# A change to a kernel

A Trainium2 kernel in raw Bass. Each change is traced through the code before it is run; then its result is given, and at the end why.

## The inputs

From the reference program:

~~~python
kernel_name = 'mk_decoder_preln_d1_seqx_r4_5abea3'
~~~

The reference program's inputs, by name, type and shape:

~~~text
x: float32 [32, 128, 512]
ctx_2048: float32 [32, 128, 512]
L0_attn_Wq: float32 [512, 512]
L0_attn_bq: float32 [512]
L0_attn_Wk: float32 [512, 512]
L0_attn_bk: float32 [512]
L0_attn_Wv: float32 [512, 512]
L0_attn_bv: float32 [512]
L0_attn_Wo: float32 [512, 512]
L0_attn_bo: float32 [512]
L0_xattn_wq: float32 [512, 512]
L0_xattn_bq: float32 [512]
L0_xattn_wkv: float32 [1024, 512]
L0_xattn_bkv: float32 [1024]
L0_xattn_wp: float32 [512, 512]
L0_xattn_bp: float32 [512]
L0_ffn_router_w: float32 [64, 512]
L0_ffn_w_gate: float32 [64, 512, 192]
L0_ffn_w_up: float32 [64, 512, 192]
L0_ffn_w_down: float32 [64, 192, 512]
~~~

## The kernel

This version passes the check below. Parts that the changes do not touch are left out, as marked.

~~~python
from contextlib import ExitStack
import numpy as np
import concourse.bass as bass
from concourse import mybir
F32 = mybir.dt.float32
F32R = mybir.dt.float32r
BF16 = mybir.dt.bfloat16
U32 = mybir.dt.uint32
ALU = mybir.AluOpType
ACT = mybir.ActivationFunctionType
AX_X = mybir.AxisListType.X
P = 128
B = 32
D = 512
KT = D // P
H = 16
DH = D // H
NG = 4
GH = H // NG
VW = DH + 1
E = 64
TOPK = 8
CAP = 128
F = 192
FP = F // 2
ROW = D + 2 * E
TOKENS = B * P
SLOTS = E * CAP
NOWHERE = 2 * SLOTS
SCALE = float(DH) ** -0.5
LN_EPS = 1e-5
ROUND = 1.5 * 2.0 ** 23
QMAX = 127.0
MASKED = -1e30
BIASES = ("q", "k", "v", "xk", "xv", "o")
NB = len(BIASES)
N_INIT = 9
BEGUN = 5
WITH_HI = 1 + 2 * KT
RING = 8
CROSS_BANK = (0, 4, 3, 1)
SELF_BANK = (2, 6, 0, 4)
def nth(ordinal, per, j):
    return (ordinal - 1) * per + j
def until(eng, semaphore, value):
    if not isinstance(value, int) or value > 0:
        eng.wait_ge(semaphore, value)
def apart(eng):
    eng.nop(nofuse=True)
def layer(nc, x, ctxT_in, qT_w, kT_w, vT_w, oT_w, xkT_w, xvT_w, xq_w, xp_w, biases, xbq, xbp, routerT,
          w_gate, w_up, w_down, cos_t, sin_t, ident_f, causal, prior, slot0, pick_t, bias_sel, out):
    routed = nc.dram_tensor("routed", (SLOTS, ROW), F32).ap()
    st = ExitStack()
    def sb(name, shape, dt=F32):
        return st.enter_context(nc.sbuf_tensor(name, shape, dt))
    def sem(name):
        return st.enter_context(nc.semaphore(name))
    with st:
        bank = st.enter_context(nc.psum_tensor("bank", [P, 8, 512], F32))
        def bank_bf16(b):
            return bank[:, b, :].bitcast(BF16)[:, 0:D]
        idf = sb("idf", [P, P])
        idb = sb("idb", [P, P], BF16)
        mask_add = sb("mask_add", [P, P], BF16)
        before = sb("before", [P, P], BF16)
# ... lines 66 to 86 left out
        xT_hi = sb("xT_hi", [P, KT, P], F32R)
        xT_lo = sb("xT_lo", [P, KT, P], F32R)
# ... lines 89 to 95 left out
        x3T = sb("x3T", [P, D])
        attT_hi = sb("attT_hi", [P, KT, P], F32R)
        attT_lo = sb("attT_lo", [P, KT, P], F32R)
        x1 = sb("x1", [P, D])
        cT_hi = sb("cT_hi", [P, KT, P], F32R)
        cT_lo = sb("cT_lo", [P, KT, P], F32R)
# ... lines 102 to 108 left out
        xatt = sb("xatt", [P, D])
# ... lines 110 to 112 left out
        row = sb("row", [P, ROW])
# ... lines 114 to 120 left out
        SMALL_AT = [0]
        def cols(n):
            SMALL_AT[0] += n
            return small[:, SMALL_AT[0] - n:SMALL_AT[0]]
# ... lines 125 to 128 left out
        sums = cols(H)
        xsums = cols(H)
        negmax = cols(H)
        l_max, e_sum, e_rs, t_sum, t_den, t_rd, t_f = (cols(1) for _ in range(7))
        top8 = router[:, 7, 0:TOPK]
        key8 = router[:, 7, 8:8 + TOPK]
# ... lines 135 to 159 left out
        d_ln = {k: sem(f"dve_ln_{k}") for k in ln}
        d_xT, d_rope, d_qT = sem("dve_xT"), sem("dve_rope"), sem("dve_qT")
        d_kbd = sem("dve_kbd")
        d_max, d_norm = sem("dve_max"), sem("dve_normed_probs")
        d_aT, d_x1 = sem("dve_attT"), sem("dve_x1")
        d_cqT = sem("dve_cqT")
        d_q8, d_xmax = sem("dve_quant_x"), sem("dve_xmax")
        d_xatt, d_o8, d_x2 = sem("dve_xatt"), sem("dve_quant_o"), sem("dve_x2")
        d_r1, d_r2 = sem("dve_route"), sem("dve_slots")
        g_pow = {k: sem(f"pool_rsqrt_{k}") for k in ln}
        g_cT = sem("pool_ctxT")
        g_x1b, g_tok = sem("pool_x1_bias"), sem("pool_token_number")
        weights_in = (("q", qT_w), ("k", kT_w), ("v", vT_w), ("xk", xkT_w), ("xv", xvT_w), ("o", oT_w))
        BY_DVE = 4
        STAGE = [probs, probsT] + [t[:, :, :, :].rearrange("p g j t -> p g (j t)") for t in (kbd, xkbd)]
        N_CONST = 12
        W = {}
        with ExitStack() as matrices:
            for name in ("q", "k", "v", "xk", "xv", "o"):
                W[name] = tuple(matrices.enter_context(nc.sbuf_tensor(f"w_{name}_{part}", [P, KT, D], F32R))
                                for part in ("hi", "lo"))
        w_gu, w_dn = [], []
        for k in range(RING):
            w_gu.append(sb(f"w_gate_up{k}", [P, 2, KT, F]))
            w_dn.append(sb(f"w_down{k}", [FP, 2, D]))
        tiles = [t[:, :, :, :].rearrange("p g j t -> p (g j t)") for t in (kbd, xkbd)] + \
                [t[:, :, :].rearrange("p g n -> p (g n)") for t in (probs, probsT)]
        rows = [tiles[k // 2][:, (k % 2) * 2 * D:][:, 0:D] for k in range(RING)]
        pair = [tiles[k // 2][:, (k % 2) * 2 * D:][:, D:D + 2] for k in range(RING)]
        share = [t[:, 1:2] for t in pair]
        rowsT = [x_in, x_res]
        gated = [xn[:, 0:F], xn2[:, 0:F]]
        hidden = [x3T[:, 0:F], xatt[:, 0:F]]
        hiddenT_hi = [sb(f"hiddenT_hi{k}", [FP, 2 * P], F32R) for k in range(2)]
        hiddenT_lo = [sb(f"hiddenT_lo{k}", [FP, 2 * P], F32R) for k in range(2)]
        matrix_tiles = [t[:, :, :].rearrange("p t n -> p (t n)")[0:FP, :]
                        for t in (xT_hi, xT_lo, attT_hi, attT_lo, cT_hi, cT_lo)]
        matrix_tiles += [sb(f"down_part{k}", [FP, D], F32R)[:, :] for k in range(2)]
        dn_hi = [matrix_tiles[0:2], matrix_tiles[2:4]]
        dn_lo = [matrix_tiles[4:6], matrix_tiles[6:8]]
        scaled_y = [x1, x2]
        token_of = [slots[:, 0:1], slots[:, 1:2]]
        s_ring = [sem(f"expert_weights_loaded{k}") for k in range(RING)]
        s_rows = [sem(f"expert_rows_loaded{k}") for k in range(RING)]
        s_added = sem("outputs_added")
        m_xT, m_gu, m_hT, m_down = sem("moe_rowsT"), sem("moe_gate_up"), sem("moe_hiddenT"), sem("moe_down")
        m_xTc, m_silu, m_hThi = sem("moe_rowsT_copied"), sem("moe_silu"), sem("moe_hiddenT_hi")
        m_dhi, m_dlo = sem("moe_down_hi"), sem("moe_down_lo")
        m_h, m_hTc, m_y = sem("moe_hidden"), sem("moe_hiddenT_copied"), sem("moe_scaled")
        gate_e = w_gate.rearrange("e (p t) f -> e p t f", t=KT)
        up_e = w_up.rearrange("e (p t) f -> e p t f", t=KT)
        down_e = w_down.rearrange("e (p u) h -> e p u h", u=2)
        routed_e = routed.rearrange("(e p) c -> e p c", p=CAP)
        def pair_of(e):
            return routed_e[e][:, bass.ds(e * 2 + D, 2)]
        def load_weights(e, k):
            nc.sync.dma_start(w_gu[k][:, 0, :, :], gate_e[e]).then_inc(s_ring[k], 16)
            nc.sync.dma_start(w_gu[k][:, 1, :, :], up_e[e]).then_inc(s_ring[k], 16)
            nc.sync.dma_start(w_dn[k][:, :, :], down_e[e]).then_inc(s_ring[k], 16)
        block = st.enter_context(nc.Block())
        @block.sync
        def _(sp):
            sp.dma_start(x_in[:, :], x[0]).then_inc(s_x_in, 16)
            for n, (name, src) in enumerate(weights_in + (("xq", xq_w), ("xp", xp_w))):
                if n == len(STAGE):
                    for dst, src_c in ((idf, ident_f), (cos_sb, cos_t), (sin_sb, sin_t), (slot_base, slot0),
                                       (pick, pick_t)):
                        sp.dma_start(dst[:, :], src_c).then_inc(s_const, 16)
                    for k, src_c in enumerate((causal, prior)):
                        sp.dma_start(x3T[:, k * P:(k + 1) * P], src_c).then_inc(s_const, 16)
                    sp.dma_start(xn2[0:2 * NB, :], biases).then_inc(s_const, 16)
                    sp.dma_start(roped[0:2 * NB, 0:NB * P], bias_sel).then_inc(s_const, 16)
                    sp.dma_start(xq_bs[:, :], xbq.rearrange("(g p) -> p g", p=P),
                                 allow_slow_non_contiguous=True).then_inc(s_const, 16)
                    sp.dma_start(xp_bias[:, :], xbp.unsqueeze(0).to_broadcast([P, D])).then_inc(s_const, 16)
                    sp.dma_start(router_w[:, :, :], routerT.rearrange("(t p) e -> p t e", p=P)).then_inc(s_const, 16)
                if n >= len(STAGE):
                    sp.wait_ge(s_lo_dve, n - len(STAGE) + 1)
                sp.dma_start(STAGE[n % 4][:, :, :], src.rearrange("(t p) n -> p t n", p=P)).then_inc(s_wload[n % 4], 16)
            def fill(quarter):
                n = E // 4
                sp.dma_start(routed.rearrange("(e p) c -> p e c", p=CAP)[:, quarter * n:(quarter + 1) * n, :],
                             empty_row[:, :].unsqueeze(1).to_broadcast([P, n, ROW])).then_inc(s_filled, 16)
            def body(cur, with_self, with_cross, last_x, filling=False):
                prev = cur - 1
                at = {k: (v if isinstance(v, int) else sp.snap(v)) for k, v in dict(
                    prev=prev, normed=nth(cur, 7, 7), x2=nth(prev, 2, 2), split=nth(prev, 2, 2), i=prev,
                    i_cross=cur - 2, i_next=cur).items()}
                if with_self:
                    until(sp, g_cT, at["split"])
                    sp.dma_start(ctx_sb[:, :].rearrange("p (t n) -> p t n", t=KT),
                                 ctxT_in[at["i"]].rearrange("(t p) n -> p t n", p=P)).then_inc(s_ctx, 16)
                    if filling:
                        fill(2)
                    if not last_x:
                        until(sp, d_ln["self"], at["normed"])
                        sp.dma_start(x_in[:, :], x[at["i_next"]]).then_inc(s_x_in, 16)
                    until(sp, d_x1, at["prev"])
                    sp.dma_start(x_res[:, :], x[at["i"]]).then_inc(s_x_res, 16)
                    if filling:
                        fill(3)
                if with_cross:
                    until(sp, d_x2, at["x2"])
                    sp.dma_start(out[at["i_cross"]], x2[:, :]).then_inc(s_x2_stored, 16)
            body(1, True, False, False)
            sp.wait_ge(s_init2, 2)
            fill(0)
            fill(1)
            sp.dma_start(out[B], empty_row[:, 0:D]).then_inc(s_filled, 16)
            body(2, True, True, False, filling=True)
            with sp.Fori(3, B) as cur:
                body(cur, True, True, False)
            body(B, True, True, True)
            sp.wait_ge(p_y, B)
# ... lines 274 to 278 left out
            def load_expert(n, e, k, first):
                if not first:
                    scaled = sp.snap(nth(n - RING, 2, 2))
                    until(sp, m_y, scaled)
                sp.dma_start(rows[k][:, :], routed_e[e][:, 0:D]).then_inc(s_rows[k], 16)
                sp.dma_start(pair[k][:, :], pair_of(e)).then_inc(s_rows[k], 16)
                if not first:
                    load_weights(e, k)
# ... lines 287 to 293 left out
        def _(pe):
            def turn(b, src, done):
                for t in range(KT):
                    last = pe.transpose(bank[:, b, t * P:(t + 1) * P], src[:, t * P:(t + 1) * P], idf[:, :])
                last.then_inc(done, 1)
            def turn_bf16(b, src, done):
                for t in range(KT):
                    last = pe.transpose(bank_bf16(b)[:, t * P:(t + 1) * P], src[:, t * P:(t + 1) * P], idb[:, :])
                last.then_inc(done, 1)
            def project(b, hi, lo, name, first=0, end=1 + 3 * KT):
                w_hi, w_lo = W[name]
                steps = [(bias_of[:, BIASES.index(name), :], bias_rows[:, :])]
                for t in range(KT):
                    steps += [(hi[:, t, :], w_hi[:, t, :]), (hi[:, t, :], w_lo[:, t, :])]
                steps += [(lo[:, t, :], w_hi[:, t, :]) for t in range(KT)]
                for k in range(first, end):
                    last = pe.matmul(bank[:, b, :], steps[k][0], steps[k][1], start=(k == 0),
                                     stop=(k == len(steps) - 1))
                return last
            def project_int8(b, src, w, done):
                for t in range(KT):
                    last = pe.matmul(bank[:, b, :], src[:, t, :], w[:, t, :], start=(t == 0), stop=(t == KT - 1))
                last.then_inc(done, 1)
            def scores(b, g, q, kb, causal_mask, done):
                last = pe.matmul(bank[:, b, :], q[:, g, :], kb[:, g, :, :].rearrange("p j t -> p (j t)"),
                                 start=True, stop=not causal_mask)
                if causal_mask:
                    last = pe.matmul(bank[:, b, :], idb[:, :], mask_add[:, :].unsqueeze(1).to_broadcast([P, GH, P]),
                                     start=False, stop=True)
                last.then_inc(done, 1)
            def turn_probs(b, g, done):
                for j in range(GH):
                    last = pe.transpose(bank[:, b, j * P:(j + 1) * P], probs[:, g, j * P:(j + 1) * P], idf[:, :])
                last.then_inc(done, 1)
            def weigh(b, g, vals, done):
                for j in range(GH):
                    h = g * GH + j
                    at = (h % 8) * VW
                    last = pe.matmul(bank[:, b, at:at + VW], probsT[:, g, j * P:(j + 1) * P], vals[:, h, :],
                                     start=True, stop=True)
                last.then_inc(done, 1)
            def weigh_turned(b, g):
                for j in range(GH):
                    h = g * GH + j
                    last = pe.matmul(bank[j * DH:(j + 1) * DH, b, g * P:(g + 1) * P], v_sb[:, h * DH:(h + 1) * DH],
                                     probsT[:, g, j * P:(j + 1) * P], start=True, stop=True)
                last.then_inc(p_pv, 1)
            def positions(m):
                until(pe, d_r1, nth(m, 11, 9))
                until(pe, d_r2, nth(m - 1, 6, 6))
                pe.matmul(bank[:, 0, E:2 * E], before[:, :], chosen[:, :], start=True, stop=False)
                pe.matmul(bank[:, 0, E:2 * E], ones_b[:, :], chosen_before[:, :], start=False,
                          stop=True).then_inc(p_pos, 1)
            def next_xT(ordinal):
                until(pe, d_ln["self"], nth(ordinal, 7, 7))
                until(pe, a_pT, nth(ordinal - 1, 4, 2))
                turn(6, xn, p_xT)
            def begin_queries(ordinal):
                until(pe, a_xT, ordinal)
                until(pe, a_xkbd, ordinal - 1)
                project(1, xT_hi, xT_lo, "q", end=WITH_HI)
            def end_queries(ordinal):
                until(pe, d_xT, ordinal)
                project(1, xT_hi, xT_lo, "q", first=WITH_HI)
            def body(cur, with_self, with_cross, with_before, last_x, then=None):
                prev = cur - 1
                if with_self:
                    project(2, xT_hi, xT_lo, "k").then_inc(p_qk, 1)
                    if then:
                        then()
                    project(6, xT_hi, xT_lo, "v").then_inc(p_v, 1)
                if with_before:
                    positions(prev - 1)
# ... lines 367 to 385 left out
                if with_self:
                    project(5, cT_hi, cT_lo, "xk", first=2 * BEGUN).then_inc(p_xk, 1)
                if with_self:
                    until(pe, d_rope, nth(cur, 4, 4))
# ... lines 390 to 418 left out
                if with_self:
                    turn(1, xk_sb, p_xkT)
                    scores(4, 3, qT, kbd, True, p_s)
                    project(3, cT_hi, cT_lo, "xv").then_inc(p_xv, 1)
                if with_cross:
                    until(pe, d_o8, nth(prev, 6, 6))
# ... lines 425 to 432 left out
                if with_self:
# ... lines 434 to 445 left out
                    until(pe, d_aT, cur)
                    project(4, attT_hi, attT_lo, "o").then_inc(p_y, 1)
                if with_cross:
                    until(pe, d_ln["ffn"], nth(prev, 7, 7))
# ... lines 450 to 452 left out
                if with_cross:
                    until(pe, a_x3T, prev)
                    for t in range(KT):
                        last = pe.matmul(bank[:, 0, 0:E], x3T[:, t * P:(t + 1) * P], router_w[:, t, :],
                                         start=(t == 0), stop=(t == KT - 1))
                    last.then_inc(p_log, 1)
            def turn_quantised_weights():
                for n, staged in enumerate((roped[:, :], rot[:, :])):
                    pe.wait_ge(s_wprep, n + 2)
                    if n == 1:
# ... lines 463 to 482 left out
            end_queries(1)
            body(1, True, False, False, False, turn_quantised_weights)
            body(2, True, True, False, False)
            with pe.Fori(3, B) as cur:
                body(cur, True, True, True, False)
            body(B, True, True, True, True)
            body(B + 1, False, True, True, True)
            positions(B)
            def turn_rows(n, k, use):
                until(pe, s_rows[k], use * 32)
                until(pe, m_xTc, n - 2)
                for t in range(KT):
                    last = pe.transpose(bank[:, k % 2, t * P:(t + 1) * P], rows[k][:, t:D:KT], idf[:, :])
                last.then_inc(m_xT, 1)
            def gate_up(n, k, use):
                until(pe, m_xTc, n)
                until(pe, s_ring[k], use * 48)
                until(pe, m_h, n - 2)
                for t in range(KT):
                    last = pe.matmul(bank[:, 2 + k % 2, 0:2 * F], rowsT[k % 2][:, t * P:(t + 1) * P],
                                     w_gu[k][:, :, t, :], start=(t == 0), stop=(t == KT - 1))
                last.then_inc(m_gu, 1)
            def down(n, k):
                until(pe, m_hTc, n)
                until(pe, m_dlo, n)
                until(pe, m_y, nth(n - 2, 2, 2))
                for u in range(2):
                    at = slice(u * P, (u + 1) * P)
                    for part, (lhsT, rhs) in enumerate(((hiddenT_hi, dn_hi), (hiddenT_hi, dn_lo), (hiddenT_lo, dn_hi))):
                        last = pe.matmul(bank[:, 6 + k % 2, :], lhsT[k % 2][:, at], rhs[k % 2][u],
                                         start=(u == 0 and part == 0), stop=(u == 1 and part == 2))
                last.then_inc(m_down, 1)
            def turn_hidden(n, k):
                until(pe, m_h, n)
                until(pe, m_hTc, n - 2)
                for u in range(2):
                    last = pe.transpose(bank[0:FP, 4 + k % 2, u * P:(u + 1) * P], hidden[k % 2][:, u:F:2], idf[:, :])
                last.then_inc(m_hT, 1)
            def step(n, k, j):
                if not isinstance(n, int) or n >= 3:
                    gate_up(n - 2, (k - 2) % RING, j + 1 if k >= 2 else j)
                if not isinstance(n, int) or n >= 4:
                    down(n - 3, (k - 3) % RING)
                turn_rows(n, k, j + 1)
                if not isinstance(n, int) or n >= 3:
                    turn_hidden(n - 2, (k - 2) % RING)
            for k in range(RING):
                step(k + 1, k, 0)
            with pe.Fori(1, E // RING) as j:
                for k in range(RING):
                    step(j * RING + (k + 1), k, j)
            for n in (E - 1, E):
                gate_up(n, (n - 1) % RING, E // RING)
                down(n - 1, (n - 2) % RING)
                turn_hidden(n, (n - 1) % RING)
            down(E, RING - 1)
        @block.scalar
        def _(act):
            def copy(dst, src, done):
                act.activation(dst, src, ACT.Copy).then_inc(done, 1)
            def spread_keys(b, kb, heads):
                for j in heads:
                    last = act.activation(kb[j * DH:(j + 1) * DH, :, j, :],
                                          bank[j * DH:(j + 1) * DH, b, :].rearrange("p (g t) -> p g t", g=NG), ACT.Copy)
                return last
            def exponentials(b, g, done, total=None):
                for j in range(GH):
                    h = g * GH + j
                    last = act.activation(probs[:, g, j * P:(j + 1) * P], bank[:, b, j * P:(j + 1) * P], ACT.Exp,
                                          bias=negmax[:, h:h + 1],
                                          **({"accum_out": total[:, h:h + 1]} if total is not None else {}))
                last.then_inc(done, 1)
            def flat(t):
                return t[:, :, :].rearrange("p t n -> p (t n)")
            def next_xT(ordinal):
                until(act, p_xT, ordinal)
                until(act, p_v, ordinal - 1)
                copy(flat(xT_hi), bank[:, 6, :], a_xT)
            def cross_exp(g, prev):
                until(act, d_xmax, nth(prev, 4, g + 1))
                until(act, p_pT, nth(prev, 4, 4))
                exponentials(CROSS_BANK[g], g, a_xexp)
            def copy_cross_probs(g, prev):
                until(act, p_xpT, nth(prev, 4, g + 1))
                until(act, p_pv, nth(prev, 4, 4))
                copy(probsT[:, g, :], bank[:, CROSS_BANK[g], :], a_xpT)
            def router_exp(m):
                until(act, d_r1, nth(m, 11, 1))
                act.activation(router[:, 0, :], bank[:, 0, 0:E], ACT.Exp, bias=l_max,
                               accum_out=e_sum).then_inc(a_rexp, 1)
            def body(cur, with_self, with_cross, with_before, last_x):
# ... lines 574 to 584 left out
                if with_cross:
                    until(act, p_cq, prev)
                    until(act, p_xkT, prev)
                    act.activation(cq[:, :], bank[:, 4, :], ACT.Copy, scale=x_s).then_inc(a_cq, 1)
                    until(act, p_cqT, prev)
                    until(act, s_x2_stored, (prev - 1) * 16)
# ... lines 591 to 617 left out
                if with_cross:
                    until(act, p_o8T, prev)
                    until(act, p_cq, prev)
                    copy(flat(xo8T), bank_bf16(5), a_o8T)
                if with_self:
                    until(act, p_xv, cur)
                    until(act, p_xpv, nth(prev, 4, 4))
                    copy(xv1[:, :, 0:DH], bank[:, 3, :].rearrange("p (h d) -> p h d", h=H), a_xv)
                    for g in range(NG):
                        until(act, p_pT, nth(cur, 4, g + 1))
                        if with_cross:
                            until(act, p_xpv, nth(prev, 4, 4))
                        copy(probsT[:, g, :], bank[:, SELF_BANK[g], :], a_pT)
                    if not last_x:
                        next_xT(cur + 1)
                if with_self:
                    until(act, p_pv, nth(cur, 4, 4))
                    until(act, p_y, prev)
                    copy(flat(attT_hi), bank[:, 3, :], a_aT)
                if with_cross:
                    until(act, p_x3T, prev)
                    copy(x3T[:, :], bank[:, 5, :], a_x3T)
            for n, (name, _) in enumerate(weights_in):
                act.wait_ge(s_wload[n % 4], 16 * (n // 4 + 1))
                act.activation(W[name][0][:, :, :], STAGE[n % 4][:, :, :], ACT.Copy).then_inc(s_hi, 1)
            next_xT(1)
            for n, dst in enumerate((xq_wT, xp_wT)):
                act.wait_ge(s_wT, n + 1)
                for t in range(KT):
                    last = act.activation(dst[:, t, :], bank_bf16(4 + t), ACT.Copy)
                last.then_inc(s_wTr, 1)
            act.wait_ge(s_wT, 3)
            act.activation(xp_row[:, :], bank[:, 3, :], ACT.Copy).then_inc(s_wTr, 1)
            act.wait_ge(s_wprep, 5)
            act.wait_ge(s_init, N_INIT)
            act.wait_ge(s_zeroed, 2)
            body(1, True, False, False, False)
            body(2, True, True, False, False)
            with act.Fori(3, B) as cur:
                body(cur, True, True, True, False)
            body(B, True, True, True, True)
            body(B + 1, False, True, True, True)
            router_exp(B)
            def copy_rows(n, k):
                until(act, m_xT, n)
                until(act, m_gu, n - 2)
                copy(rowsT[k % 2][:, :], bank[:, k % 2, :], m_xTc)
            def silu(n, k):
                until(act, m_gu, n)
                until(act, m_h, n - 2)
                act.activation(gated[k % 2], bank[:, 2 + k % 2, 0:F], ACT.Silu).then_inc(m_silu, 1)
            def down_hi(n, k, use):
                until(act, s_ring[k], use * 48)
                until(act, m_down, n - 2)
                for u in range(2):
                    last = act.activation(dn_hi[k % 2][u], w_dn[k][:, u, :], ACT.Copy)
                last.then_inc(m_dhi, 1)
            def hidden_hi(n, k):
                until(act, m_hT, n)
                copy(hiddenT_hi[k % 2][:, :], bank[0:FP, 4 + k % 2, 0:2 * P], m_hThi)
            def step(n, k, j):
                if not isinstance(n, int) or n >= 3:
                    silu(n - 2, (k - 2) % RING)
                    down_hi(n - 2, (k - 2) % RING, j + 1 if k >= 2 else j)
                copy_rows(n, k)
                if not isinstance(n, int) or n >= 3:
                    hidden_hi(n - 2, (k - 2) % RING)
            for k in range(RING):
                step(k + 1, k, 0)
            with act.Fori(1, E // RING) as j:
                for k in range(RING):
                    step(j * RING + (k + 1), k, j)
            for n in (E - 1, E):
                silu(n, (n - 1) % RING)
                down_hi(n, (n - 1) % RING, E // RING)
                hidden_hi(n, (n - 1) % RING)
        @block.vector
        def _(dve):
            def norm_start(kind, src, m):
                s, c = d_ln[kind], ln[kind]
                dve.bn_stats(c["stats"], src).then_inc(s, 1)
                until(dve, s, nth(m, 7, 1))
                apart(dve)
                dve.bn_aggr(c["mv"], c["stats"]).then_inc(s, 1)
                until(dve, s, nth(m, 7, 2))
                dve.tensor_scalar(c["v"], c["mv"][:, 1:2], LN_EPS, None, ALU.add).then_inc(s, 1)
            def norm_end(kind, src, dst, m):
                s, c = d_ln[kind], ln[kind]
                until(dve, g_pow[kind], m)
                dve.scalar_tensor_tensor(out=c["t"], in0=c["v"], scalar=c["r0"], in1=c["r0"], op0=ALU.mult,
                                         op1=ALU.mult).then_inc(s, 1)
                until(dve, s, nth(m, 7, 4))
                dve.tensor_scalar(c["u"], c["t"], -0.5, 1.5, ALU.mult, ALU.add).then_inc(s, 1)
                until(dve, s, nth(m, 7, 5))
                dve.tensor_tensor(c["r"], c["u"], c["r0"], ALU.mult).then_inc(s, 1)
                until(dve, s, nth(m, 7, 6))
                dve.tensor_scalar(dst, src, c["mv"][:, 0:1], c["r"], ALU.subtract, ALU.mult).then_inc(s, 1)
            def quantise(step, src, tmp, dst, amax, scale, rscale, s, m, free, free_value):
# ... lines 716 to 727 left out
                if step == 6:
                    until(dve, free, free_value)
                    dve.tensor_scalar(dst, tmp, ROUND, None, ALU.subtract).then_inc(s, 1)
            def quantise_x(step, m):
                quantise(step, xn2[:, :], xatt[:, :], xq8[:, :], x_amax, x_s, x_rs, d_q8, m, p_o8T, m - 1)
            def quantise_o(step, m):
                quantise(step, xatt[:, :], xn2[:, :], xo8[:, :], o_amax, o_s, o_rs, d_o8, m, p_q8T, m)
            def low_part(dst, b, hi, done):
                dve.tensor_tensor(dst[:, :, :].rearrange("p t n -> p (t n)"), bank[:, b, :],
                                  hi[:, :, :].rearrange("p t n -> p (t n)").bitcast(F32), ALU.subtract).then_inc(done, 1)
            def group_max(b, g, ready, value, done):
                until(dve, ready, value)
                dve.tensor_reduce(negmax[:, g * GH:(g + 1) * GH], bank[:, b, :].rearrange("p (j k) -> p j k", j=GH),
                                  AX_X, ALU.max, negate=True).then_inc(done, 1)
            def average(half_, b, dst, total, done, m, ready):
                until(dve, ready, nth(m, 4, 2 + 2 * half_))
                o = bank[:, b, 0:8 * VW].rearrange("p (h d) -> p h d", h=8)
                t = total[:, 8 * half_:8 * half_ + 8]
                dve.reciprocal(t, o[:, :, DH]).then_inc(done, 1)
                until(dve, done, nth(m, 4, 2 * half_ + 1))
                dve.tensor_tensor(dst[:, 256 * half_:256 * half_ + 256].rearrange("p (h d) -> p h d", h=8),
                                  o[:, :, 0:DH], t.unsqueeze(2).to_broadcast([P, 8, DH]),
                                  ALU.mult).then_inc(done, 1)
            def slot_candidates(m):
                m01, ok, at = (router[:, k, :] for k in (2, 3, 4))
                until(dve, p_pos, m)
                dve.scalar_tensor_tensor(out=ok, in0=bank[:, 0, E:2 * E], scalar=float(CAP), in1=m01,
                                         op0=ALU.is_lt, op1=ALU.mult).then_inc(d_r2, 1)
                dve.scalar_tensor_tensor(out=at, in0=bank[:, 0, E:2 * E], scalar=-1.0, in1=slot_base[:, :],
                                         op0=ALU.mult, op1=ALU.add).then_inc(d_r2, 1)
            def route_slots(m):
                s = d_r2
                ok, at, key = (router[:, k, :] for k in (3, 4, 5))
                until(dve, s, nth(m, 6, 2))
                dve.tensor_tensor(key, ok, at, ALU.mult).then_inc(s, 1)
                until(dve, s, nth(m, 6, 3))
                apart(dve)
                dve.max(key8, key).then_inc(s, 1)
                until(dve, s, nth(m, 6, 4))
                until(dve, s_scatter, nth(m - 1, 16 * TOPK, 16 * TOPK))
                dve.tensor_scalar(slots[:, :], key8, -1.0, float(NOWHERE), ALU.mult, ALU.add).then_inc(s, 1)
                dve.tensor_tensor(chosen_before[:, :], chosen_before[:, :], chosen[:, :], ALU.add).then_inc(s, 1)
            def next_xT(ordinal):
                until(dve, a_xT, ordinal)
                until(dve, p_v, ordinal - 1)
                low_part(xT_lo, 6, xT_hi, d_xT)
# ... lines 774 to 886 left out
            def norm_probs(g, cur):
                until(dve, a_exp, nth(cur, 4, g + 1))
                own = sums[:, g * GH:(g + 1) * GH]
                dve.reciprocal(own, own).then_inc(d_norm, 1)
                until(dve, d_norm, nth(cur, 8, 2 * g + 1))
                heads = probs[:, g, :].rearrange("p (j k) -> p j k", j=GH)
                dve.tensor_tensor(heads, heads, own.unsqueeze(2).to_broadcast([P, GH, P]), ALU.mult).then_inc(d_norm, 1)
            def self_max(g, cur, with_cross):
                if with_cross:
                    until(dve, a_xexp, nth(cur - 1, 4, g + 1))
                group_max(SELF_BANK[g], g, p_s, nth(cur, 4, g + 1), d_max)
            def route(step, m):
# ... lines 899 to 913 left out
                if step == 4:
                    until(dve, s, nth(m, 11, 5))
                    dve.tensor_scalar(t_den, t_sum, e_rs, 1e-20, ALU.mult, ALU.add).then_inc(s, 1)
                    dve.tensor_scalar(m01, left, 0.0, None, ALU.is_lt).then_inc(s, 1)
                if step == 5:
                    until(dve, s, nth(m, 11, 7))
# ... lines 920 to 933 left out
            def chained(instruction):
                chain[0] += 1
                instruction.then_inc(d_wchain, 1)
                dve.wait_ge(d_wchain, chain[0])
            for n, (name, _) in enumerate(weights_in[:BY_DVE]):
                hi, lo = W[name]
                dve.wait_ge(s_hi, n + 1)
# ... lines 941 to 945 left out
            chained(dve.tensor_tensor(lo_b, both, hi_b, ALU.subtract))
            chained(dve.tensor_scalar(lo_b, lo_b, pick[:, 1:2], None, ALU.mult))
            dve.scalar_tensor_tensor(out=bias_rows[:, :], in0=hi_b, scalar=pick[:, 0:1], in1=lo_b,
                                     op0=ALU.mult, op1=ALU.add).then_inc(s_wprep, 1)
            next_xT(1)
            dve.wait_ge(s_init, N_INIT)
            for n, (src, dst, ws) in enumerate(((STAGE[2], roped[:, :], xq_ws), (STAGE[3], rot, xp_ws))):
                whole = dst[:, :].bitcast(BF16).rearrange("p (g n) -> p g n", g=KT)
                am = rstep[:, 0:KT]
                rs = rstep[:, KT:2 * KT]
# ... lines 956 to 963 left out
                if n == 1:
                    dve.wait_ge(s_lo_pool, len(weights_in) - BY_DVE)
                dve.tensor_scalar(whole, src[:, :, :], ROUND, None, ALU.subtract).then_inc(s_wprep, 1)
            for g in range(KT):
                last = dve.tensor_scalar(xn2[:, g * P:(g + 1) * P], idf[:, :], xp_ws[:, g:g + 1], None, ALU.mult)
            last.then_inc(s_wprep, 1)
            dve.tensor_scalar(xq_ws[:, :], xq_ws[:, :], SCALE, None, ALU.mult)
            dve.tensor_scalar(xq_bs[:, :], xq_bs[:, :], SCALE, None, ALU.mult).then_inc(s_wprep, 1)
            dve.wait_ge(s_wprep, 5)
            dve.wait_ge(s_wT, 3)
            dve.wait_ge(s_zeroed, 2)
            body(1, True, False, False, False)
            body(2, True, True, False, False)
            with dve.Fori(3, B) as cur:
                body(cur, True, True, True, False)
            body(B, True, True, True, True)
            body(B + 1, False, True, True, True)
            for routing in range(1, 8):
                route(routing, B)
            slot_candidates(B)
            route_slots(B)
            def multiply(n, k):
                until(dve, m_silu, n)
                until(dve, m_hT, n - 2)
                dve.tensor_tensor(hidden[k % 2], bank[:, 2 + k % 2, F:2 * F], gated[k % 2],
                                  ALU.mult).then_inc(m_h, 1)
            def scale_output(n, k, use):
                until(dve, s_added, (n - 2) * 16)
                until(dve, s_rows[k], use * 32)
                dve.tensor_copy(token_of[k % 2], pair[k][:, 0:1]).then_inc(m_y, 1)
                until(dve, m_down, n)
                dve.tensor_scalar(scaled_y[k % 2][:, :], bank[:, 6 + k % 2, :], share[k], None,
                                  ALU.mult).then_inc(m_y, 1)
            def lo_parts(n, k):
                until(dve, m_dhi, n)
                until(dve, m_down, n - 2)
                for u in range(2):
                    last = dve.tensor_tensor(dn_lo[k % 2][u], w_dn[k][:, u, :], dn_hi[k % 2][u].bitcast(F32),
                                             ALU.subtract)
                last.then_inc(m_dlo, 1)
                until(dve, m_hThi, n)
                dve.tensor_tensor(hiddenT_lo[k % 2][:, :], bank[0:FP, 4 + k % 2, 0:2 * P],
                                  hiddenT_hi[k % 2][:, :].bitcast(F32), ALU.subtract).then_inc(m_hTc, 1)
            def step(n, k, j):
                if not isinstance(n, int) or n >= 2:
                    multiply(n - 1, (k - 1) % RING)
                    lo_parts(n - 1, (k - 1) % RING)
                if not isinstance(n, int) or n >= 3:
                    scale_output(n - 2, (k - 2) % RING, j + 1 if k >= 2 else j)
            for k in range(RING):
                step(k + 1, k, 0)
            with dve.Fori(1, E // RING) as j:
                for k in range(RING):
                    step(j * RING + (k + 1), k, j)
            multiply(E, RING - 1)
            lo_parts(E, RING - 1)
            scale_output(E - 1, RING - 2, E // RING)
            scale_output(E, RING - 1, E // RING)
        @block.gpsimd
        def _(pool):
            def rsqrt(kind, m):
                c = ln[kind]
                until(pool, d_ln[kind], nth(m, 7, 3))
                pool.tensor_tensor(c["r0"], c["v"], half[:, :], ALU.pow).then_inc(g_pow[kind], 1)
            def scatter(m):
                until(pool, d_r2, nth(m, 6, 5))
                until(pool, g_tok, m)
                apart(pool)
                for k in range(TOPK):
                    pool.indirect_dma_start(routed, bass.IndirectOffsetOnAxis(ap=slots[:, k:k + 1], axis=0),
                                            row[:, :], None, bounds_check=SLOTS - 1,
                                            oob_is_err=False).then_inc(s_scatter, 16)
            def number_tokens(m):
                until(pool, s_scatter, nth(m - 1, 16 * TOPK, 16 * TOPK))
                apart(pool)
                pool.tensor_scalar(row[:, D:ROW:2], row[:, D:ROW:2], float(P), None, ALU.add).then_inc(g_tok, 1)
            def body(cur, with_self, with_cross, with_before, last_x):
                prev = cur - 1
                if with_self:
                    until(pool, s_ctx, cur * 16)
                    until(pool, p_xv, prev)
                    apart(pool)
                    pool.tensor_copy(cT_hi[:, :, :].rearrange("p t n -> p (t n)"), ctx_sb[:, :]).then_inc(g_cT, 1)
                if with_cross:
                    rsqrt("cross", prev)
                if with_self:
                    until(pool, g_cT, nth(cur, 2, 1))
                    pool.tensor_tensor(cT_lo[:, :, :].rearrange("p t n -> p (t n)"), ctx_sb[:, :],
                                       cT_hi[:, :, :].rearrange("p t n -> p (t n)").bitcast(F32),
                                       ALU.subtract).then_inc(g_cT, 1)
                if with_cross:
                    until(pool, d_ln["cross"], nth(prev, 7, 7))
                    pool.tensor_tensor(x1[:, :], x1[:, :], xp_bias[:, :], ALU.add).then_inc(g_x1b, 1)
                if with_self and not last_x:
                    rsqrt("self", cur + 1)
                if with_before:
# ... lines 1060 to 1077 left out
            for n in range(BY_DVE, len(weights_in)):
                hi, lo = W[weights_in[n][0]]
                pool.wait_ge(s_hi, n + 1)
                pool.tensor_tensor(lo[:, :, :], STAGE[n % 4][:, :, :], hi[:, :, :].bitcast(F32),
                                   ALU.subtract).then_inc(s_lo_pool, 1)
            for n, kb in enumerate((kbd, xkbd)):
                pool.wait_ge(s_wprep, n + 2)
                pool.memset(kb[:, :, :, :], 0.0).then_inc(s_zeroed, 1)
            pool.iota(row[:, D:ROW:2], pattern=[[0, E]], base=-P, channel_multiplier=1,
                      allow_small_or_imprecise_dtypes=True).then_inc(s_init2, 1)
            pool.wait_ge(s_init2, 3)
            body(1, True, False, False, False)
            body(2, True, True, False, False)
            pool.wait_ge(s_filled, 16 * 5)
            with pool.Fori(3, B) as cur:
                body(cur, True, True, True, False)
            body(B, True, True, True, True)
            body(B + 1, False, True, True, True)
            scatter(B)
            pool.wait_ge(s_scatter, 16 * TOPK * B)
            def add_output(n, k):
                until(pool, m_y, nth(n, 2, 2))
                until(pool, s_added, (n - 1) * 16)
                apart(pool)
                pool.indirect_dma_start(out.rearrange("b p d -> (b p) d"),
                                        bass.IndirectOffsetOnAxis(ap=token_of[k % 2], axis=0),
                                        scaled_y[k % 2][:, :], None, bounds_check=TOKENS + P - 1,
                                        oob_is_err=True, compute_op=ALU.add).then_inc(s_added, 16)
            for k in range(RING):
                add_output(k + 1, k)
            with pool.Fori(1, E // RING) as j:
                for k in range(RING):
                    add_output(j * RING + (k + 1), k)
            pool.wait_ge(s_added, 16 * E)
def tables():
    theta = np.float32(10000.0) ** (np.float32(-2.0) * np.arange(DH // 2, dtype=np.float32) / np.float32(DH))
    ang = np.arange(1, P + 1, dtype=np.float32)[:, None] * theta[None, :].astype(np.float32)
    cos, sin = np.cos(ang), np.sin(ang)
    p = np.arange(P)
    of_bias = np.arange(2 * NB)[:, None] // 2 == np.arange(NB)[None, :]
    return {
        "cos_t": np.concatenate([cos, cos], 1).astype(np.float32),
        "sin_t": np.concatenate([-sin, sin], 1).astype(np.float32),
        "pick_t": (np.arange(2 * NB)[:, None] % 2 == np.arange(2)[None, :]).astype(np.float32),
        "bias_sel": np.repeat(of_bias.astype(np.float32), P, axis=1),
        "ident_f": np.eye(P, dtype=np.float32),
        "causal": np.where(p[None, :] > p[:, None], MASKED, 0.0).astype(np.float32),
        "prior": (p[:, None] < p[None, :]).astype(np.float32),
        "slot0": np.tile(np.float32(NOWHERE) - CAP * np.arange(E, dtype=np.float32), (P, 1)).astype(np.float32),
    }
def kernel(**inputs):
    from concourse import bacc
    from concourse.bass_utils import run_bass_kernel_spmd
    a = {k: np.asarray(v) for k, v in inputs.items()}
    wkv, bkv = a["L0_xattn_wkv"], a["L0_xattn_bkv"]
    arrays = {
        "x": a["x"], "ctxT_in": a["ctx_2048"].transpose(0, 2, 1),
        "qT_w": a["L0_attn_Wq"].T, "kT_w": a["L0_attn_Wk"].T, "vT_w": a["L0_attn_Wv"].T, "oT_w": a["L0_attn_Wo"].T,
        "xkT_w": wkv[:D].T, "xvT_w": wkv[D:].T, "xq_w": a["L0_xattn_wq"], "xp_w": a["L0_xattn_wp"],
        "biases": np.repeat(np.stack([a["L0_attn_bq"], a["L0_attn_bk"], a["L0_attn_bv"], bkv[:D], bkv[D:],
                                      a["L0_attn_bo"]]), 2, axis=0),
        "xbq": a["L0_xattn_bq"], "xbp": a["L0_xattn_bp"],
        "routerT": a["L0_ffn_router_w"].T, "w_gate": a["L0_ffn_w_gate"], "w_up": a["L0_ffn_w_up"],
        "w_down": a["L0_ffn_w_down"], **tables(),
    }
    arrays = {k: np.ascontiguousarray(v) for k, v in arrays.items()}
    nc = bacc.Bacc("TRN2", target_bir_lowering=False, num_devices=1)
    args = {k: nc.dram_tensor(f"in_{k}", v.shape, mybir.dt.from_np(v.dtype), kind="ExternalInput").ap()
            for k, v in arrays.items()}
    out = nc.dram_tensor("out", (B + 1, P, D), F32, kind="ExternalOutput").ap()
    layer(nc, out=out, **args)
    result = run_bass_kernel_spmd(nc, [{f"in_{k}": v for k, v in arrays.items()}], core_ids=[0])
    return result.results[0]["out"][:B]
~~~

## The check

Each version is built for the chip and then run in the instruction-level simulator with its race detector on. The run must end, and the outputs must be finite and agree with the reference within bounds. A version can fail by a data race, a semaphore race, a deadlock, NaN or inf, wrong values, a read of memory that it has not written, or a refusal by the build. The simulator fills memory that was never written with NaN and refuses most reads of bytes that still belong to an earlier tile.

## Change 1, to the kernel above

~~~diff
--- before.py
+++ after.py
@@ -22,7 +22,8 @@
 TOPK = 8
 CAP = 128
 F = 192
-FP = F // 2
+FT = F - P
+HALF = D // 2
 ROW = D + 2 * E
 TOKENS = B * P
 SLOTS = E * CAP
@@ -181,7 +182,7 @@
         w_gu, w_dn = [], []
         for k in range(RING):
             w_gu.append(sb(f"w_gate_up{k}", [P, 2, KT, F]))
-            w_dn.append(sb(f"w_down{k}", [FP, 2, D]))
+            w_dn.append(sb(f"w_down{k}", [P, D + HALF]))
         tiles = [t[:, :, :, :].rearrange("p g j t -> p (g j t)") for t in (kbd, xkbd)] + \
                 [t[:, :, :].rearrange("p g n -> p (g n)") for t in (probs, probsT)]
         rows = [tiles[k // 2][:, (k % 2) * 2 * D:][:, 0:D] for k in range(RING)]
@@ -189,14 +190,13 @@
         share = [t[:, 1:2] for t in pair]
         rowsT = [x_in, x_res]
         gated = [xn[:, 0:F], xn2[:, 0:F]]
-        hidden = [x3T[:, 0:F], xatt[:, 0:F]]
-        hiddenT_hi = [sb(f"hiddenT_hi{k}", [FP, 2 * P], F32R) for k in range(2)]
-        hiddenT_lo = [sb(f"hiddenT_lo{k}", [FP, 2 * P], F32R) for k in range(2)]
-        matrix_tiles = [t[:, :, :].rearrange("p t n -> p (t n)")[0:FP, :]
-                        for t in (xT_hi, xT_lo, attT_hi, attT_lo, cT_hi, cT_lo)]
-        matrix_tiles += [sb(f"down_part{k}", [FP, D], F32R)[:, :] for k in range(2)]
-        dn_hi = [matrix_tiles[0:2], matrix_tiles[2:4]]
-        dn_lo = [matrix_tiles[4:6], matrix_tiles[6:8]]
+        hidden = [x3T[:, 0:2 * P], xatt[:, 0:2 * P]]
+        hiddenT_hi = [sb(f"hiddenT_hi{k}", [P, 2 * P], F32R) for k in range(2)]
+        hiddenT_lo = [sb(f"hiddenT_lo{k}", [P, 2 * P], F32R) for k in range(2)]
+        whole = [t[:, :, :].rearrange("p t n -> p (t n)") for t in (xT_hi, xT_lo, attT_hi, attT_lo, cT_hi, cT_lo)]
+        dn_hi = [(whole[2 * k], whole[4][:, k * HALF:(k + 1) * HALF]) for k in range(2)]
+        dn_lo = [(whole[2 * k + 1], whole[5][:, k * HALF:(k + 1) * HALF]) for k in range(2)]
+        dn_in = (slice(0, D), slice(D, D + HALF))
         scaled_y = [x1, x2]
         token_of = [slots[:, 0:1], slots[:, 1:2]]
         s_ring = [sem(f"expert_weights_loaded{k}") for k in range(RING)]
@@ -208,14 +208,14 @@
         m_h, m_hTc, m_y = sem("moe_hidden"), sem("moe_hiddenT_copied"), sem("moe_scaled")
         gate_e = w_gate.rearrange("e (p t) f -> e p t f", t=KT)
         up_e = w_up.rearrange("e (p t) f -> e p t f", t=KT)
-        down_e = w_down.rearrange("e (p u) h -> e p u h", u=2)
+        down_e = w_down
         routed_e = routed.rearrange("(e p) c -> e p c", p=CAP)
         def pair_of(e):
             return routed_e[e][:, bass.ds(e * 2 + D, 2)]
         def load_weights(e, k):
             nc.sync.dma_start(w_gu[k][:, 0, :, :], gate_e[e]).then_inc(s_ring[k], 16)
             nc.sync.dma_start(w_gu[k][:, 1, :, :], up_e[e]).then_inc(s_ring[k], 16)
-            nc.sync.dma_start(w_dn[k][:, :, :], down_e[e]).then_inc(s_ring[k], 16)
+            nc.sync.dma_start(w_dn[k][:, :], down_e[e]).then_inc(s_ring[k], 16)
         block = st.enter_context(nc.Block())
         @block.sync
         def _(sp):
@@ -506,17 +506,22 @@
                 until(pe, m_hTc, n)
                 until(pe, m_dlo, n)
                 until(pe, m_y, nth(n - 2, 2, 2))
-                for u in range(2):
-                    at = slice(u * P, (u + 1) * P)
-                    for part, (lhsT, rhs) in enumerate(((hiddenT_hi, dn_hi), (hiddenT_hi, dn_lo), (hiddenT_lo, dn_hi))):
-                        last = pe.matmul(bank[:, 6 + k % 2, :], lhsT[k % 2][:, at], rhs[k % 2][u],
-                                         start=(u == 0 and part == 0), stop=(u == 1 and part == 2))
+                parts = ((hiddenT_hi, dn_hi), (hiddenT_hi, dn_lo), (hiddenT_lo, dn_hi))
+                for c, (lhsT, rhs) in enumerate(parts):
+                    last = pe.matmul(bank[:, 6 + k % 2, :], lhsT[k % 2][:, 0:P], rhs[k % 2][0], start=(c == 0),
+                                     stop=(c == 2))
+                    if c < 2:
+                        own = slice(c * FT, (c + 1) * FT)
+                        for lhsT, rhs in parts:
+                            pe.matmul(bank[:, 6 + k % 2, c * HALF:(c + 1) * HALF], lhsT[k % 2][own, P:2 * P],
+                                      rhs[k % 2][1][own, :], start=False, stop=False)
                 last.then_inc(m_down, 1)
             def turn_hidden(n, k):
                 until(pe, m_h, n)
                 until(pe, m_hTc, n - 2)
                 for u in range(2):
-                    last = pe.transpose(bank[0:FP, 4 + k % 2, u * P:(u + 1) * P], hidden[k % 2][:, u:F:2], idf[:, :])
+                    last = pe.transpose(bank[:, 4 + k % 2, u * P:(u + 1) * P], hidden[k % 2][:, u * P:(u + 1) * P],
+                                        idf[:, :])
                 last.then_inc(m_hT, 1)
             def step(n, k, j):
                 if not isinstance(n, int) or n >= 3:
@@ -670,11 +675,11 @@
                 until(act, s_ring[k], use * 48)
                 until(act, m_down, n - 2)
                 for u in range(2):
-                    last = act.activation(dn_hi[k % 2][u], w_dn[k][:, u, :], ACT.Copy)
+                    last = act.activation(dn_hi[k % 2][u], w_dn[k][:, dn_in[u]], ACT.Copy)
                 last.then_inc(m_dhi, 1)
             def hidden_hi(n, k):
                 until(act, m_hT, n)
-                copy(hiddenT_hi[k % 2][:, :], bank[0:FP, 4 + k % 2, 0:2 * P], m_hThi)
+                copy(hiddenT_hi[k % 2][:, :], bank[:, 4 + k % 2, 0:2 * P], m_hThi)
             def step(n, k, j):
                 if not isinstance(n, int) or n >= 3:
                     silu(n - 2, (k - 2) % RING)
@@ -985,7 +990,8 @@
             def multiply(n, k):
                 until(dve, m_silu, n)
                 until(dve, m_hT, n - 2)
-                dve.tensor_tensor(hidden[k % 2], bank[:, 2 + k % 2, F:2 * F], gated[k % 2],
+                dve.tensor_tensor(hidden[k % 2][:, 0:F], bank[:, 2 + k % 2, F:2 * F], gated[k % 2], ALU.mult)
+                dve.tensor_tensor(hidden[k % 2][:, F:2 * P], bank[:, 2 + k % 2, F + P:2 * F], gated[k % 2][:, P:F],
                                   ALU.mult).then_inc(m_h, 1)
             def scale_output(n, k, use):
                 until(dve, s_added, (n - 2) * 16)
@@ -998,11 +1004,11 @@
                 until(dve, m_dhi, n)
                 until(dve, m_down, n - 2)
                 for u in range(2):
-                    last = dve.tensor_tensor(dn_lo[k % 2][u], w_dn[k][:, u, :], dn_hi[k % 2][u].bitcast(F32),
+                    last = dve.tensor_tensor(dn_lo[k % 2][u], w_dn[k][:, dn_in[u]], dn_hi[k % 2][u].bitcast(F32),
                                              ALU.subtract)
                 last.then_inc(m_dlo, 1)
                 until(dve, m_hThi, n)
-                dve.tensor_tensor(hiddenT_lo[k % 2][:, :], bank[0:FP, 4 + k % 2, 0:2 * P],
+                dve.tensor_tensor(hiddenT_lo[k % 2][:, :], bank[:, 4 + k % 2, 0:2 * P],
                                   hiddenT_hi[k % 2][:, :].bitcast(F32), ALU.subtract).then_inc(m_hTc, 1)
             def step(n, k, j):
                 if not isinstance(n, int) or n >= 2:
@@ -1129,7 +1135,7 @@
     from concourse import bacc
     from concourse.bass_utils import run_bass_kernel_spmd
     a = {k: np.asarray(v) for k, v in inputs.items()}
-    wkv, bkv = a["L0_xattn_wkv"], a["L0_xattn_bkv"]
+    wkv, bkv, down = a["L0_xattn_wkv"], a["L0_xattn_bkv"], a["L0_ffn_w_down"]
     arrays = {
         "x": a["x"], "ctxT_in": a["ctx_2048"].transpose(0, 2, 1),
         "qT_w": a["L0_attn_Wq"].T, "kT_w": a["L0_attn_Wk"].T, "vT_w": a["L0_attn_Wv"].T, "oT_w": a["L0_attn_Wo"].T,
@@ -1138,7 +1144,8 @@
                                       a["L0_attn_bo"]]), 2, axis=0),
         "xbq": a["L0_xattn_bq"], "xbp": a["L0_xattn_bp"],
         "routerT": a["L0_ffn_router_w"].T, "w_gate": a["L0_ffn_w_gate"], "w_up": a["L0_ffn_w_up"],
-        "w_down": a["L0_ffn_w_down"], **tables(),
+        "w_down": np.concatenate([down[:, :P], np.concatenate([down[:, P:, :HALF], down[:, P:, HALF:]], 1)], 2),
+        **tables(),
     }
     arrays = {k: np.ascontiguousarray(v) for k, v in arrays.items()}
     nc = bacc.Bacc("TRN2", target_bir_lowering=False, num_devices=1)
~~~

### Trace

1. The hunks, in order.
 - Constants: `FP` (96) goes; `FT` = 64 and `HALF` = 256 come.
 - `w_dn[k]`: [96, 2, 512] becomes [128, 768].
 - `hidden` widens from 192 to 256 columns of x3T/xatt. `hiddenT_*` get 128 partitions. `down_part*` go. `dn_hi`/`dn_lo` are re-dealt over the six xT/attT/cT tiles, and `dn_in` is new.
 - `down_e` and the `w_dn` DMA lose the u axis.
 - PE `down`: nine matmuls instead of six, in bank 6 + k%2. `turn_hidden`: two full 128x128 transposes into bank 4 + k%2.
 - ACT `down_hi`/`hidden_hi`: new slices.
 - DVE `multiply`: two instructions. `lo_parts`: new slices.
 - Host: `w_down` is repacked.

2. Host packing. `down[:, :P]` is (64, 128, 512). The inner concatenate on axis 1 stacks (64, 64, 256) twice into (64, 128, 256). The outer one on axis 2 gives (64, 128, 768). Row p therefore holds W[p, 0:512]. Its tail holds W[128+p, 0:256] for p < 64 and W[64+p, 256:512] for p >= 64. `down_e[e]` is [128, 768], which matches `w_dn[k][:, :]`. Three DMAs still feed `s_ring`, so `use * 48` stands.

3. Does the hidden vector arrive in the matching order? The gate_up bank has gate at 0:192 and up at 192:384. The first multiply writes hidden 0:192. The second reads bank columns `F + P:2 * F` = 320:384, which is up[128:192], times gated 128:192, and writes 192:256 (64 columns each). Transposing block u=1 (columns 128:256) puts hidden 128..191 on partitions 0..63 and the same values again on 64..127. Every one of the 256 columns is written before PE reads it.

4. The sum in `down`. Main parts: hi·hi, hi·lo and lo·hi over rows 0..127, all 512 columns. For c=0, own = 0:64 and columns 0:256 get hidden[128:192] times W[128:192, 0:256]. For c=1, own = 64:128 and columns 256:512 get the other half. The inner loop rebinds `lhsT, rhs`, but `enumerate(parts)` rebinds them again before the next main matmul, and the tuple is untouched. Indices: `rhs[k % 2][0]` is the [128, 512] part and `rhs[k % 2][1][own, :]` is [64, 256]. Each product is counted exactly once.

5. Written bits. The c=0 main matmul has start=True and covers all 512 columns and 128 partitions, so every bit is set afterwards. The tails and later mains have start=False and add. stop=True comes on c=2, the last issued, and `last` names that instruction, so `m_down` rises at the group's end. The Trainium skill's page on TensorE says that matmuls complete in program order, so the tails are in as well.

6. Row tiles. Could the K=64 matmuls at rows 0 and at rows 64 write bank 6 at once? The Trainium skill's PSUM page warns that two TensorE writes from different row tiles into one bank × quadrant collide. The order is main, three tails on rows 0:64, main (all 128 rows), three tails on rows 64:128, main. The three tails within a group share one row tile. Between the two groups stands a matmul occupying every row, which overlaps both, so the disjoint tiles are never adjacent. The next expert writes the other bank, starting with full-height work. Operands start at partitions 0 or 64 on both sides, which match and are legal row positions. The output starts at partition 0.

7. Unsemaphored neighbour on DVE. The first multiply has no increment. DVE is a strict FIFO, and the increment sits on the second instruction, which reads and writes the same tiles. The two outputs are disjoint (0:192, 192:256), so neither reads the other. WAR: `m_hT` n-2 covers PE's reading of hidden. `m_h` n-2 at gate_up and silu now fires after both reads. Each instruction has one PSUM input, and all operands start at partition 0.

8. Re-dealt tiles, k=0: hi = xT_hi and cT_hi[0:256], lo = xT_lo and cT_lo[0:256]. k=1: attT_hi, attT_lo, and columns 256:512 of cT_*. There is no overlap among the eight pieces. Is ACT's first write of cT_hi ordered after Pool and PE? Pool wrote it and read it for cT_lo in body(B); PE consumed it up to `p_xv`. `down_hi(1)` follows `silu(1)`, which waits m_gu >= 1, incremented by PE after all its layer work. PE's projections include lo, so Pool's second instruction must have fed them; the printed `until(act, p_xv, cur)` adds another link. PE's own g_cT wait lies in left-out lines that this change does not touch.

9. DVE's first writes of xT_lo, attT_lo and cT_lo follow m_dhi >= 1 or 2, which comes after the ACT point in step 8. PE's reads of them are therefore past too.

10. Steady state, n=9, k=0. ACT `down_hi(9)` waits s_ring[0] >= 96 and m_down >= 7, so dn_hi[0] is free. DVE waits m_dhi >= 9 and m_down >= 7. PE `down(9)` waits m_hTc >= 9 and m_dlo >= 9. `hidden_hi(9)` follows `down_hi(9)` on ACT, so hiddenT_hi[0] is past down(7). For n=64, k=7 the same counts hold: s_ring[7] >= 8·48 = 384 and m_down >= 62. No increment count changed, so the cycle structure is unchanged.

11. Reload of `w_dn[k]` waits m_y = 2(n-8), which follows m_down, then m_dlo and m_dhi. Both readers of the slot are done.

12. Space and overlay. Ring: 8 × (6144 + 3072) = 73728 bytes, formerly 81920. hiddenT stays 4 × 1024, and down_part's 4096 goes. The total is 77824 bytes against the matrices' 98304 beneath, so it fits. The ring now overlays other offsets of the q..o matrices. Is any of them still read? SP waits `p_y` >= B first, and "o" is the last projection PE issues. hiddenT is written only after m_hT.

13. Banks 4 and 5 on partitions 96..127 are newly used by the transposes. Earlier readers were ACT and DVE in the layer body; `turn_hidden(1)` waits m_h >= 1 from DVE, itself behind m_silu from ACT. Later uses have m_hTc n-2, behind both readers.

14. Names. `whole` is also assigned inside the vector function, where it is local; `lo_parts` uses `dn_lo`, so nothing is shadowed. The bitcasts on the 256-wide slices keep 4-byte elements. F32R tiles are written by ACT or DVE as F32R before PE reads them.

15. Weighing. No fault was found. The riskiest new access is the pair of half-height row tiles accumulating in one bank. It closes on the full-height `lhsT[k % 2][:, 0:P]` matmul issued between them, with the first one carrying `start=(c == 0)` over the whole bank. What remains uncertain is how the builder treats half-height F32R operands at partition 64. The forecast is a pass.

Verdict before the run: it passes the check (chance of passing: 88 in 100).

### Result

The version failed with a data race.

~~~text
PsumBankConflict: PSUM bank conflict (core 0): PE WRITE(bank) and the earlier PE WRITE(bank) both use PSUM bank 6, partitions 0-31, and nothing orders them: the earlier instruction is PE instruction #6462 and engine PE is only synchronized with PE instructions through #6454. PSUM collision: two Tensor Engine matmuls from different row tiles (stationary operands at SBUF partitions 0 and 64, tiling mode 64x128) write the same PSUM bank quadrant (partitions 0-127 and 0-127) without ordering. The PE array runs different row tiles of one tiling mode concurrently; on trn2 this is NRT error 1004 (PSUM_COLLISION) at 4 or more fp32 columns per matmul and silently wrong sums at 1-2 columns.
Prior Instruction I-1571 :  PE Matmult out=[dt.float32@bank_set+3072:[[4096, 128], [1, 256]]] in=[dt.float32r@cT_hi_set:[[512, 64], [1, 256]], dt.float32r@hiddenT_lo0_set+128:[[256, 64], [1, 128]]] start_tensor_calc=False stop_tensor_calc=False tile_size=(64, 128) tile_position=(0, 0) 
Current Instruction I-1573 :  PE Matmult out=[dt.float32@bank_set+3328:[[4096, 128], [1, 256]]] in=[dt.float32r@cT_hi_set+32768:[[512, 64], [1, 256]], dt.float32r@hiddenT_hi0_set+16512:[[256, 64], [1, 128]]] start_tensor_calc=False stop_tensor_calc=False tile_size=(64, 128) tile_position=(64, 0) 
~~~

## Trying a fix

The message names two PE writes of bank 6. I-1571, #6462, is the last c=0 tail: `hiddenT_lo`, partition 0, start 3072 = 6 * 512. I-1573 is the first c=1 tail: partition 64 (32768 = 64 * 512 in `cT_hi`), start 3328 = 3072 + `HALF`. Columns differ, but both cover partitions 0-127 of one bank from different row tiles of mode 64x128. `own = slice(c * FT, (c + 1) * FT)` set this off. PE is synchronized only through #6454; the full-height matmul between them, on which step 6 of the trace relied, is queue order and no wait. A repair must let the c=0 tails complete before a c=1 tail starts. An increment on the last c=0 tail and a PE wait serve both banks and keep the packing. Two experts sharing a bank are already ordered through `m_down` and `m_y`; no other printed place pairs such row tiles.

~~~diff
--- before.py
+++ after.py
@@ -206,4 +206,5 @@
         m_xTc, m_silu, m_hThi = sem("moe_rowsT_copied"), sem("moe_silu"), sem("moe_hiddenT_hi")
         m_dhi, m_dlo = sem("moe_down_hi"), sem("moe_down_lo")
+        m_tail = sem("moe_down_tail")
         m_h, m_hTc, m_y = sem("moe_hidden"), sem("moe_hiddenT_copied"), sem("moe_scaled")
         gate_e = w_gate.rearrange("e (p t) f -> e p t f", t=KT)
@@ -513,7 +514,11 @@
                     if c < 2:
                         own = slice(c * FT, (c + 1) * FT)
+                        if c == 1:
+                            until(pe, m_tail, n)
                         for lhsT, rhs in parts:
-                            pe.matmul(bank[:, 6 + k % 2, c * HALF:(c + 1) * HALF], lhsT[k % 2][own, P:2 * P],
-                                      rhs[k % 2][1][own, :], start=False, stop=False)
+                            tail = pe.matmul(bank[:, 6 + k % 2, c * HALF:(c + 1) * HALF], lhsT[k % 2][own, P:2 * P],
+                                             rhs[k % 2][1][own, :], start=False, stop=False)
+                        if c == 0:
+                            tail.then_inc(m_tail, 1)
                 last.then_inc(m_down, 1)
             def turn_hidden(n, k):
~~~

Each expert n raises `m_tail` once, on its third c=0 tail, and PE waits for n before its c=1 tails, so the reported pair is ordered in bank 6 and likewise in bank 7. The increment precedes its wait on PE, so no deadlock arises; the next increment comes after the wait, so the count is not raced. SBUF use stays. One semaphore more should fit. The remaining risk is a second fault that this stop hid. Chance of passing: 88 in 100.

The patched version passed the check.

The run confirms that an order between the two tail groups clears the conflict; the patched version was not run on a chip. The wait cures the fault and keeps the packing. The first try's "A repair must let the c=0 tails complete before a c=1 tail starts" is too strong: tails in separate banks would not need that wait.

## Why change 1 failed

The deciding rule is on the Trainium skill's PSUM page: TensorE writes from different row tiles of one tiling mode into one bank × quadrant collide unless software orders them, and disjoint columns do not help. Before the change, the operands of every matmul in `down` began at partition 0, so none of them was on another row tile. The hazard class is real on trn2; whether the full-height matmul between would keep these two tiles apart on a chip was not run.

The trace in hindsight. Step 6 went wrong. It named the right pair and the right rule, then closed it with "Between the two groups stands a matmul occupying every row, which overlaps both, so the disjoint tiles are never adjacent." It assumed that a full-array matmul orders its neighbours. The rule asks for synchronization by software, and `down` had no semaphore wait between the c=0 and c=1 tails; the patched version adds one.

Step 5's statement that matmuls complete in program order holds, but it does not exclude overlap: as the message says, the PE array runs different row tiles of one tiling mode concurrently.

Step 15 repeated the false closure and put the remaining doubt on half-height F32R operands at partition 64. The build accepted those, and the patched version still uses them.

To carry over. When matmuls on different row tiles of one tiling mode would write the same PSUM bank × quadrant, move one of them to another bank or quadrant, or put an explicit wait between them. Disjoint columns, or a full-height matmul issued between them, do not satisfy the checker.
